# A change to a kernel

A Trainium2 kernel in raw Bass. Each change is traced through the code before it is run; then its result is given, and at the end why.

## The inputs

From the reference program:

~~~python
kernel_name = 'mk_early_fusion_d2_tok_img1024_r4_f9e221'
~~~

The reference program's inputs, by name, type and shape:

~~~text
x: float32 [64, 3, 96, 96]
txt: float32 [64, 32, 256]
L0_tok_W: float32 [256, 768]
L0_tok_b: float32 [256]
L0_tok_cls_token: float32 [1, 1, 256]
L0_tok_pos_embed: float32 [1, 37, 256]
L0_attn_Wk: float32 [256, 256]
L0_attn_bk: float32 [256]
L0_attn_Wq: float32 [256, 256]
L0_attn_bq: float32 [256]
L0_attn_Wv: float32 [256, 256]
L0_attn_bv: float32 [256]
L0_attn_Wp: float32 [256, 256]
L0_attn_bp: float32 [256]
L0_ffn_W1: float32 [1024, 256]
L0_ffn_b1: float32 [1024]
L0_ffn_W2: float32 [256, 1024]
L0_ffn_b2: float32 [256]
L1_attn_B_w: float32 [128, 256]
L1_attn_C_w: float32 [256, 128]
L1_attn_log_A: float32 [128]
L1_attn_D_param: float32 [256]
L1_ffn_router_w: float32 [256, 8]
L1_ffn_w0_kernel: float32 [8, 256, 1368]
L1_ffn_w1_kernel: float32 [8, 256, 1368]
L1_ffn_wo_kernel: float32 [8, 1368, 256]
~~~

## The kernel

This version passes the check below. Parts that the changes do not touch are left out, as marked.

~~~python
from contextlib import ExitStack
import concourse.bass as bass
from concourse import mybir
F32 = mybir.dt.float32
F32R = mybir.dt.float32r
BF16 = mybir.dt.bfloat16
U32 = mybir.dt.uint32
ALU = mybir.AluOpType
ACT = mybir.ActivationFunctionType
AX = mybir.AxisListType.X
P = 128
B = 64
# ... lines 13 to 15 left out
D = 256
KD = D // P
NTOK = B * L
SEQ = 4
T = SEQ * L
NCH = B // SEQ
TT = 92
TPC = T // TT
NTILE = NTOK // TT
G = 8
TPG = NTILE // G
GSEQ = B // G
PD = 768
KP = PD // P
GP = GSEQ * NPATCH
# ... lines 31 to 33 left out
E = 8
CAP = 140
H = 1368
HT = [(i * P, min(P, H - i * P)) for i in range(-(-H // P))]
NH = len(HT)
SLOTS = G * CAP
CHUNKS = [(0, 374), (374, 374), (748, 372)]
NJ = len(CHUNKS)
NC = CHUNKS[0][1]
ST = 3
# ... lines 44 to 50 stand in the diff
MASKED = -1e30
ROUND = 12582912.0
def slot_tiles(n):
    a = -(-n // ST)
    return [(0, a), (a, a), (2 * a, n - 2 * a)]
SMAX = slot_tiles(NC)[0][1]
def fixed(c):
    return isinstance(c, int)
def fusion_kernel(nc, patches, txt, cls, pos0, pos, tok_b, w_patch, w_k, w_q, w_vT, w_p, b_k, b_q, b_v, b_p,
                  rot_cos, rot_sin, mask, w1T, b1, w2T, b2, b_wT, c_wT, log_a, d_param, w_r,
                  w0, w1, wo, ident, upper, tokno, slotbase, revno, out):
    ctx = ExitStack()
    with ctx:
        def sem(name):
            return ctx.enter_context(nc.semaphore(name))
        def sbuf(stack, name, shape, dt=F32):
            return stack.enter_context(nc.sbuf_tensor(name, shape, dt))
        xrows = nc.dram_tensor("xrows", (NROW, ROW), F32).ap()
        idt = sbuf(ctx, "idt", [P, P])
        wst = sbuf(ctx, "wst", [P, 2 * KD, H])
        wost = sbuf(ctx, "wost", [P, NH, D])
# ... lines 72 to 83 left out
        epst = sbuf(pre, "epst", [TT, TPC])
# ... lines 85 to 107 left out
        wr = sbuf(pre, "wr", [P, KD, E])
# ... lines 109 to 157 left out
        hs = [sbuf(pre, f"hs{u}", [P, T]) for u in range(2)]
        shi = [sbuf(pre, f"shi{u}", [P, T], F32R) for u in range(2)]
        slo = [sbuf(pre, f"slo{u}", [P, T], F32R) for u in range(2)]
        lv = sbuf(pre, "lv", [TT, TPC])
        rlv = sbuf(pre, "rlv", [TT, TPC])
        rst = sbuf(pre, "rst", [TT, TPC, 6])
        rmv = sbuf(pre, "rmv", [TT, TPC, 2])
        rrstd = sbuf(pre, "rrstd", [TT, TPC])
        rnb = sbuf(pre, "rnb", [TT, TPC])
        xf = [sbuf(pre, f"xf{u}", [P, KD, T]) for u in range(2)]
        lg = sbuf(pre, "lg", [TT, TPG, E])
        r8 = [sbuf(pre, f"r8{i}", [TT, TPG, E]) for i in range(3)]
# ... lines 170 to 174 left out
        r1 = [sbuf(pre, f"r1{i}", [TT, TPG]) for i in range(3)]
        top = sbuf(pre, "top", [TT, TPG, 2])
        t2 = [sbuf(pre, f"t2{i}", [TT, TPG, 2]) for i in range(4)]
# ... lines 178 to 198 stand in the diff
        def banks(t, n, m=P):
            return t[0:m, :].rearrange("p (k n) -> p k n", k=2)[:, :, 0:n]
        def tok3(t):
# ... lines 202 to 204 left out
        wp_hi wp_lo ehi_done elo_done e_ps e_emb e_txt e_tr e_h
        bn_done mv_done ve_done mn_done rstd_done nb_done xn_done xT_done hi_done lo_done
# ... lines 207 to 213 stand in the diff
        s = {n: sem(n) for n in names}
        scattered = [s["scattered0"], s["scattered1"], s["scattered2"]]
        added = [s["added0"], s["added1"], s["added2"]]
        patch_loaded, txt_loaded, row_loaded = [s["patch0"], s["patch1"]], [s["txt0"], s["txt1"]], [s["row0"], s["row1"], s["row2"]]
        block = ctx.enter_context(nc.Block())
        def stand_alone(e):
            e.sem_inc(s["passed"], 1)
        def chunks(e, body, n, before_last=None):
# ... lines 222 to 226 left out
            if before_last:
                before_last()
# ... lines 229 to 234 stand in the diff
                body(c, c % 2, c // 2)
        def live(c, lag):
            return not fixed(c) or 0 <= c - lag < NCH
        def live_group(i, lag):
            return not fixed(i) or 0 <= i - lag < G
        def tiles(a, c, n=TPC):
            return a[:, c * n:(c + 1) * n, :] if fixed(c) else a[:, bass.ds(c * n, n), :]
        GPC = 3
# ... lines 243 to 254 left out
        zrow = wflat[:, 4096:4096 + ROW]
        tst = [wflat[:, 4400 + u * 512:4912 + u * 512].rearrange("p (k b n) -> p k b n", k=KD, b=GSEQ) for u in range(2)]
        state_ps = S[:, 0:T]
# ... lines 258 to 271 stand in the diff
            sp.dma_start(wost[0:HT[-1][1], full, :],
                         wo[one, full * P:H, :].rearrange("e p n -> (e p) n")).then_inc(s["wo_load"], 16)
        def load_rows(sp, e, j):
            c0, n = CHUNKS[j]
            a, last = slot_tiles(n)[0][1], slot_tiles(n)[2][1]
            ex = xrows.rearrange("(e r) n -> e r n", e=E)[bass.ds(e, 1)]
            sp.dma_start(gr[j][0:a, 0:2, :],
                         ex[:, c0:c0 + 2 * a, :].rearrange("e (t p) n -> (e p) t n", p=a)).then_inc(row_loaded[j], 16)
            sp.dma_start(gr[j][0:last, 2, :],
                         ex[:, c0 + 2 * a:c0 + n, :].rearrange("e p n -> (e p) n")).then_inc(row_loaded[j], 16)
        @block.sync
        def _(sp):
# ... lines 284 to 313 left out
            sp.dma_start(xrows.rearrange("(p a) n -> p a n", p=P),
                         zrow.unsqueeze(1).to_broadcast([P, NROW // P, ROW])).then_inc(s["xz_done"], 16)
            sp.wait_ge(s["xz_done"], 16)
# ... lines 317 to 341 stand in the diff
            for t in range(TPC):
                i = nc.vector.bn_stats(st[:, t, :], tiles(h, c)[:, t, :])
# ... lines 344 to 402 left out
        def add_back(dve, r, c):
            dve.wait_ge(s["res_tr"], r + 1)
            nc.vector.tensor_tensor(tiles(h, c), tiles(h, c), tok3(X), ALU.add).then_inc(s["res_added"], 1)
        def back_transpose(pe, r, n):
            pe.wait_ge(s["res_sb"], r + 1)
            pe.wait_ge(s["lo_done"], n + 1)
            for t in range(TPC):
                for k in range(KD):
                    i = nc.tensor.transpose(tok3(X)[:, t, k * P:(k + 1) * P], oT[:, k, t * TT:(t + 1) * TT], idt[:])
            i.then_inc(s["res_tr"], 1)
# ... lines 413 to 417 left out
        def _(pe):
# ... lines 419 to 573 left out
            def skip_term(c, u):
                pe.wait_ge(s["res_sb"], 2 * NCH + c)
                for m in range(KD):
                    mm3(banks(O, T)[:, m, :], dhi[:, m, :], dlo[:, m, :], xhi[u][:, m, :], xlo[u][:, m, :], True, False)
            def state_term(c, u):
                pe.wait_ge(s["s_lo"], c + 1)
                for m in range(KD):
# ... lines 581 to 605 stand in the diff
                    n = TPG - 1 - t
                    nc.tensor.matmul(before[:, t + 1:, :], ones[:], m16[:, t:t + 1, :].to_broadcast([TT, n, 2 * E]),
                                     start=False, stop=t == TPG - 2)
                for t in range(TPG):
                    i = nc.tensor.matmul(counts, ones[:], m16[:, t, 0:E], start=t == 0, stop=t == TPG - 1)
                i.then_inc(s["rt_pe"], 1)
            def ssm(c, u, half):
# ... lines 613 to 630 left out
                if u == 1 and live_group(half, ROUTE // 2):
                    if live(c, 5):
                        pe.wait_ge(s["lg_taken"], c - 4)
# ... lines 634 to 636 left out
                if live(c, 4):
                    if u == 1 and live_group(half, ROUTE // 2):
                        pe.wait_ge(s["rt"], (half - ROUTE // 2) * RT_ALL + RT_TAKEN)
# ... lines 640 to 646 stand in the diff
                    pe.wait_ge(s["gx_lo"], e * NJ + j)
                n = CHUNKS[j][1]
                for t, (a0, a) in enumerate(slot_tiles(n)):
                    for k in range(KD):
# ... lines 651 to 660 stand in the diff
                    for i, (h0, hn) in enumerate(HT):
                        if j == 0:
                            pe.wait_ge(s["w_lo"], e * NH + i + 1)
                        pe.wait_ge(s["hm_done"], q * NH + (NH + i - 1 if i else NH))
# ... lines 665 to 678 stand in the diff
                            if t == 0:
                                pe.wait_ge(s["mlo_done"], q * NH + i + 2)
                                if j == 0:
                                    pe.wait_ge(s["wo_lo"], e * NH + i + 1)
                            lh, ll = mhi[0:hn, i, a0:a0 + a], mlo[0:hn, i, a0:a0 + a]
                            nc.tensor.matmul(o, lh, wohi[0:hn, i, :], start=i == 0, stop=False)
# ... lines 685 to 691 stand in the diff
        def _(act):
            for k, half in ((slice(0, KH), s["wp_a"]), (slice(KH, KP), s["wp_b"])):
                act.dma_start(wp_st[:, k, :], w_patch[:, k, :]).then_inc(half, 16)
            act.preload_act_table_set("natural_log_exp_and_others")
            def embed_out(g):
                for c, src in enumerate((X, O)):
                    act.wait_ge(s["e_tr"], g * 2 + c + 1)
                    nc.scalar.activation(tiles(h, g * 2 + c), tok3(src), ACT.Copy).then_inc(s["e_h"], 1)
# ... lines 700 to 730 left out
            def result(r, src_done, count, bias):
                act.wait_ge(src_done, count)
                if not (fixed(r) and r == 0):
                    act.wait_ge(s["res_tr"], r)
                if bias is None:
                    i = nc.scalar.activation(oT[:], banks(O, T), ACT.Copy)
                else:
                    for m in range(KD):
                        i = nc.scalar.activation(oT[:, m, :], banks(O, T)[:, m, :], ACT.Identity, bias=bias[:, m:m + 1])
                i.then_inc(s["res_sb"], 1)
# ... lines 741 to 770 left out
            def ffn(c, u, first, last):
# ... lines 772 to 774 left out
                for f in range(KF):
# ... lines 776 to 781 left out
                    nc.scalar.activation(hhi[:, f, :], quarter[f % 4][:, 0:T], ACT.Relu,
                                         bias=b1t[:, f:f + 1]).then_inc(s["f_relu"], 1)
                    if f == 1:
                        ln_hi(act, n + 1, 1 - u)
                if last:
                    result(NCH + c - 1, s["f_down"], c * KF, b2t)
                    result(NCH + c, s["f_down"], (c + 1) * KF, b2t)
            chunks(act, ffn, NCH)
# ... lines 790 to 852 stand in the diff
                    for i, (h0, hn) in enumerate(HT):
                        act.wait_ge(s["up_ps"], q * NH + i + 1)
                        act.wait_ge(s["hm_done"], q * NH + i - 1 + NH)
                        nc.scalar.activation(gl[i % 2][0:hn, 0:n], banks((S, R)[i % 2], n, hn)[:, 0, :],
# ... lines 857 to 881 stand in the diff
        @block.vector
        def _(dve):
            nc.vector.memset(mhalf[:], -0.5).then_inc(s["set_pool"], 1)
            nc.vector.memset(epst[:], EPS).then_inc(s["set_pool"], 1)
# ... lines 886 to 888 left out
            for k in (slice(0, KH), slice(KH, KP)):
                half = 1 if k.start == 0 else 2
# ... lines 891 to 904 left out
            def place_patches(g):
# ... lines 906 to 908 left out
                for k in range(KD):
                    src = (S, R)[g % 2][:, k * 512:k * 512 + GP].rearrange("p (b n) -> p b n", b=GSEQ)
# ... lines 911 to 986 left out
            def ffn(c, u, first, last):
                n = c + NCH
                def split(f):
# ... lines 990 to 1010 left out
            full = [TT, TPG, E]
            def step(g, k, ins, after=None):
                ins.then_inc(s["rt"], 1)
                dve.wait_ge(s["rt"], g * RT_ALL + (k if after is None else after))
                return k + 1
            def less_max(g):
                k = step(g, 1, V.tensor_reduce(r1[0][:], lg[:], AX, ALU.max))
                step(g, k, V.tensor_tensor(r8[0][:], lg[:], r1[0][:].unsqueeze(2).to_broadcast(full), ALU.subtract))
            def choose(g):
                dve.wait_ge(s["rt_act"], g + 1)
                k = step(g, 3, V.tensor_reduce(r1[1][:], r8[1][:], AX, ALU.add))
                k = step(g, k, V.reciprocal(r1[2][:], r1[1][:]))
                k = step(g, k, V.tensor_tensor(r8[0][:], r8[1][:], r1[2][:].unsqueeze(2).to_broadcast(full), ALU.mult))
                for choice in range(2):
                    src = r8[0] if choice == 0 else r8[2]
# ... lines 1026 to 1028 left out
                    k = step(g, k, V.tensor_tensor(r8[1][:], r8[1][:], rev[:].unsqueeze(1).to_broadcast(full), ALU.mult))
                    k = step(g, k, V.tensor_reduce(r1[0][:], r8[1][:], AX, ALU.max))
                    k = step(g, k, V.tensor_tensor(m, r8[1][:], r1[0][:].unsqueeze(2).to_broadcast(full), ALU.is_equal))
# ... lines 1032 to 1038 stand in the diff
            def place(g):
                one = slice(g, g + 1) if fixed(g) else bass.ds(g, 1)
                k = RT_TAKEN + 1
# ... lines 1042 to 1054 left out
                k = step(g, k, V.tensor_scalar(tiles(slot, g, TPG), t2[1][:], BIG, None, ALU.add))
                assert k == RT_ALL + 1
            nc.vector.tensor_copy(rows[:, :, D], tno[:]).then_inc(s["tno_done"], 1)
# ... lines 1058 to 1077 stand in the diff
                    dve.wait_ge(s["s_ps"], c + 1)
                    if not (fixed(c) and c < 2):
                        dve.wait_ge(s["s_lo"], c - 1)
                    for b in range(SEQ):
                        bs = slice(b * L, (b + 1) * L)
# ... lines 1083 to 1095 stand in the diff
                if live(c, -2):
# ... lines 1097 to 1123 stand in the diff
                dve.wait_ge(row_loaded[j], e * 32 + 32)
                if not (fixed(e) and e == 0):
                    for t in range(ST):
                        dve.wait_ge(added[t], (e * NJ + j - NJ + 1) * 16)
                a, last = slot_tiles(CHUNKS[j][1])[0][1], slot_tiles(CHUNKS[j][1])[2][1]
                for n, ts in ((a, slice(0, 2)), (last, slice(2, 3))):
                    nc.vector.tensor_copy(tix[j][0:n, ts], gr[j][0:n, ts, D])
                    i = nc.vector.tensor_copy(gate[j][0:n, ts].unsqueeze(2), gr[j][0:n, ts, bass.ds(e + D + 1, 1)])
                i.then_inc(s["meta"], 1)
            def gx_split(j, q):
                n = CHUNKS[j][1]
# ... lines 1135 to 1145 stand in the diff
                        hn = HT[i][1]
                        dve.wait_ge(s["mhi_done"], q * NH + i + 1)
                        nc.vector.tensor_tensor(mlo[0:hn, i, 0:n], hm[i % 2][0:hn, 0:n], mhi[0:hn, i, 0:n].bitcast(F32),
                                                ALU.subtract).then_inc(s["mlo_done"], 1)
                    for i, (h0, hn) in enumerate(HT):
                        dve.wait_ge(s["mlo_done"], q * NH + max(i, 1))
                        dve.wait_ge(s["gl_done"], q * NH + i + 1)
                        nc.vector.tensor_tensor(hm[i % 2][0:hn, 0:n], gl[i % 2][0:hn, 0:n],
# ... lines 1154 to 1173 stand in the diff
        @block.gpsimd
        def _(pool):
            nc.gpsimd.memset(zrow, 0.0).then_inc(s["zero_ready"], 1)
# ... lines 1177 to 1223 left out
            def ssm(c, u, half):
                def dispatch(choice):
                    if live_group(half, SCATTER // 2):
                        g = half - SCATTER // 2
                        pool.wait_ge(s["rt"], (g + 1) * RT_ALL)
                        pool.wait_ge(s["rows_done"], g * 2 + 2)
                        for t in range(TPC):
                            k = g * TPG + (u * TPC + t)
                            pool.indirect_dma_start(out=xrows, out_offset=bass.IndirectOffsetOnAxis(slot[:, k, choice:choice + 1], 0),
                                                    in_=rows[:, k, :], in_offset=None, bounds_check=NROW - 1,
                                                    oob_is_err=False).then_inc(scattered[g // GPC], 16)
                dispatch(0)
# ... lines 1236 to 1242 stand in the diff
                    for t, (a0, a) in enumerate(slot_tiles(n)):
                        pool.wait_ge(s["y_sb"], q * ST + t + 1 + ST)
                        if j == 0 and t == 0 and not first:
                            for before_ in range(ST):
                                pool.wait_ge(added[before_], e * (NJ * 16))
                        stand_alone(pool)
                        pool.indirect_dma_start(out=out, out_offset=bass.IndirectOffsetOnAxis(tix[j][0:a, t:t + 1], 0),
                                                in_=ys[t][0:a, :], in_offset=None, bounds_check=NTOK - 1,
                                                oob_is_err=False, compute_op=ALU.add).then_inc(added[t], 16)
# ... lines 1252 to 1287 left out
        w0=a["L1_ffn_w0_kernel"], w1=a["L1_ffn_w1_kernel"], wo=a["L1_ffn_wo_kernel"],
# ... lines 1289 to 1301 left out
~~~

## The check

Each version is built for the chip and then run in the instruction-level simulator with its race detector on. The run must end, and the outputs must be finite and agree with the reference within bounds. A version can fail by a data race, a semaphore race, a deadlock, NaN or inf, wrong values, a read of memory that it has not written, or a refusal by the build. The simulator fills memory that was never written with NaN and refuses most reads of bytes that still belong to an earlier tile.

## Change 1, to the kernel above

~~~diff
--- before.py
+++ after.py
@@ -44,7 +44,7 @@
 NROW = E * SLOTS
 ROW = D + 1 + E
 BIG = 65536.0
-ROWS_PAD = 8600
+ROWS_PAD = 10080
 EPS = 1e-5
 QEPS = 1e-5
 SCALE = float(D) ** -0.5
@@ -178,21 +178,32 @@
         pad = sbuf(pre, "pad", [P, ROWS_PAD])
         rows = sbuf(pre, "rows", [TT, NTILE, ROW])
         pre.close()
-        assert 4 * 4 * KD * H <= 4 * NTILE * D, "w0 and w1, split before the rows are dispatched, fit in the place of h"
+        H_EARLY = 11
+        WL_EARLY = 9
+        mhi = sbuf(ctx, "mhi", [P, NH, NC], F32R)
+        mlo = sbuf(ctx, "mlo", [P, NH, NC], F32R)
+        wohi = sbuf(ctx, "wohi", [P, NH, D], F32R)
+        gap0 = sbuf(ctx, "gap0", [P, 1232])
+        wolo = sbuf(ctx, "wolo", [P, NH, D], F32R)
+        gap1 = sbuf(ctx, "gap1", [P, 800])
+        wlo_late = [sbuf(ctx, f"wlo{i}", [P, 2 * KD, HT[i][1]], F32R) for i in range(WL_EARLY, NH)]
+        gap2 = sbuf(ctx, "gap2", [P, 5096])
         whi = sbuf(ctx, "whi", [P, 2 * KD, H], F32R)
-        wlo = sbuf(ctx, "wlo", [P, 2 * KD, H], F32R)
-        wohi = sbuf(ctx, "wohi", [P, NH, D], F32R)
-        wolo = sbuf(ctx, "wolo", [P, NH, D], F32R)
-        gxhi = [sbuf(ctx, f"gxhi{j}", [P, KD, NC], F32R) for j in range(NJ)]
-        gxlo = [sbuf(ctx, f"gxlo{j}", [P, KD, NC], F32R) for j in range(NJ)]
-        gr = [sbuf(ctx, f"gr{j}", [SMAX, ST, ROW]) for j in range(NJ)]
-        gate = [sbuf(ctx, f"gate{j}", [SMAX, ST]) for j in range(NJ)]
-        tix = [sbuf(ctx, f"tix{j}", [SMAX, ST], U32) for j in range(NJ)]
+        wlo = [sbuf(ctx, f"wlo{i}", [P, 2 * KD, HT[i][1]], F32R) for i in range(WL_EARLY)] + wlo_late
+        gr, gate, tix, gxhi, gxlo = ([None] * NJ for _ in range(5))
+        def row_buffers(j):
+            gr[j] = sbuf(ctx, f"gr{j}", [SMAX, ST, ROW])
+            gxhi[j] = sbuf(ctx, f"gxhi{j}", [P, KD, NC], F32R)
+            gxlo[j] = sbuf(ctx, f"gxlo{j}", [P, KD, NC], F32R)
+            gate[j] = sbuf(ctx, f"gate{j}", [SMAX, ST])
+            tix[j] = sbuf(ctx, f"tix{j}", [SMAX, ST], U32)
+        row_buffers(0)
         gl = [sbuf(ctx, f"gl{i}", [P, NC]) for i in range(2)]
         hm = [sbuf(ctx, f"hm{i}", [P, NC]) for i in range(2)]
-        mhi = sbuf(ctx, "mhi", [P, NH, NC], F32R)
-        mlo = sbuf(ctx, "mlo", [P, NH, NC], F32R)
         ys = [sbuf(ctx, f"ys{i}", [SMAX, D]) for i in range(ST)]
+        gap3 = sbuf(ctx, "gap3", [P, 200])
+        row_buffers(1)
+        row_buffers(2)
         def psum(name):
             return ctx.enter_context(nc.psum_tensor(name, [P, 1024], F32))
         X, O, S, R = psum("X"), psum("O"), psum("S"), psum("R")
@@ -207,7 +218,7 @@
         k_ps q_ps v_ps zk_done zq_done rk_cos rq_cos rot_k rot_q kR_done qR_done v_done w_ps wm_done wa_done we_done wl_done
         wp_done ao_ps f_ps f_relu f_split f_down s_ps s_scan s_hi s_lo so_ps
         res_sb res_tr res_added
-        h_out rbn_done rmv_done lv_done rlv_done rrs_done rnb_done rows_done rxT_done rx_done
+        h_out_a h_out_b rbn_done rmv_done lv_done rlv_done rrs_done rnb_done rows_done rxT_done rx_done
         lg_ps lg_taken tno_done rt rt_act rt_pe scattered0 scattered1 scattered2 xz_done
         w_load wo_load w_hi w_lo wo_hi wo_lo row0 row1 row2 gx_ps gx_hi gx_lo meta
         up_ps gl_done hm_done mhi_done mlo_done y_ps y_sb added0 added1 added2""".split()
@@ -229,6 +240,7 @@
             body(n - 2, 0, False, False)
             body(n - 1, 1, False, True)
         ROUTE, SCATTER, END = 6, 8, NCH + 6
+        LAST = G - 1
         WARM = 16
         def pipeline(body, end):
             for c in range(end):
@@ -258,14 +270,19 @@
         logit_ps = S[0:TT, 512:512 + TPC * E].rearrange("p (t e) -> p t e", t=TPC)
         before = S[0:TT, 640:640 + TPG * 2 * E].rearrange("p (t e) -> p t e", e=2 * E)
         counts = S[0:TT, 768:768 + E]
+        late_logits = X[0:TT, 512:512 + TPC * E].rearrange("p (t e) -> p t e", t=TPC)
+        late_before = X[0:TT, 0:TPG * 2 * E].rearrange("p (t e) -> p t e", e=2 * E)
+        late_counts = X[0:TT, 128:128 + E]
         RT_CHOICES, RT_TAKEN, RT_ALL = 16, 18, 30
         def pair8(a):
             return a[:].rearrange("p t (c e) -> p t c e", c=2)
-        def load_expert(sp, e):
+        def load_up(sp, e):
             one = bass.ds(e, 1)
             for i, w in enumerate((w0, w1)):
                 sp.dma_start(wst[:, i * KD:(i + 1) * KD, :],
                              w[one].rearrange("e (k p) h -> (e p) k h", p=P)).then_inc(s["w_load"], 16)
+        def load_down(sp, e):
+            one = bass.ds(e, 1)
             full = NH - 1
             sp.dma_start(wost[:, 0:full, :],
                          wo[one, 0:full * P, :].rearrange("e (t p) n -> (e p) t n", p=P)).then_inc(s["wo_load"], 16)
@@ -317,25 +334,40 @@
             sp.wait_ge(s["set_dve"], 3)
             sp.wait_ge(s["set_pe"], 2)
             sp.wait_ge(s["quant"], 2 + 6 * KF)
-            load_expert(sp, 0)
-            with sp.Fori(0, NCH) as c:
+            load_up(sp, 0)
+            load_down(sp, 0)
+            out_tiles = out.rearrange("(t p) n -> p t n", p=TT)
+            with sp.Fori(0, H_EARLY) as c:
                 sp.wait_ge(s["res_added"], c + (2 * NCH + 1))
-                sp.dma_start(out.rearrange("(t p) n -> p t n", p=TT)[:, bass.ds(c * TPC, TPC), :],
-                             tiles(h, c)).then_inc(s["h_out"], 16)
-            sp.wait_ge(s["h_out"], 16 * NCH)
-            sp.wait_ge(s["rt"], G * RT_ALL)
+                sp.dma_start(out_tiles[:, bass.ds(c * TPC, TPC), :], tiles(h, c)).then_inc(s["h_out_a"], 16)
+            sp.wait_ge(scattered[0], 16 * 2 * TPG * GPC)
+            load_rows(sp, 0, 0)
+            for c in range(H_EARLY, NCH):
+                sp.wait_ge(s["res_added"], c + (2 * NCH + 1))
+                sp.dma_start(out_tiles[:, c * TPC:(c + 1) * TPC, :], tiles(h, c)).then_inc(s["h_out_b"], 16)
+            sp.wait_ge(scattered[1], 16 * 2 * TPG * GPC)
+            load_rows(sp, 0, 1)
+            sp.wait_ge(s["w_lo"], NH)
+            load_up(sp, 1)
+            sp.wait_ge(scattered[2], 16 * 2 * TPG * (G - 2 * GPC))
+            load_rows(sp, 0, 2)
+            sp.wait_ge(s["wo_lo"], NH)
+            load_down(sp, 1)
             for j in range(NJ):
-                sp.wait_ge(scattered[j], 16 * 2 * TPG * min(GPC, G - GPC * j))
-                load_rows(sp, 0, j)
-            with sp.Fori(0, E - 1) as e:
+                sp.wait_ge(s["gx_ps"], j + 1)
+                sp.wait_ge(s["meta"], j + 1)
+                load_rows(sp, 1, j)
+            with sp.Fori(1, E - 1) as e:
                 sp.wait_ge(s["w_lo"], e * NH + NH)
+                load_up(sp, e + 1)
                 sp.wait_ge(s["wo_lo"], e * NH + NH)
-                load_expert(sp, e + 1)
+                load_down(sp, e + 1)
                 for j in range(NJ):
                     sp.wait_ge(s["gx_ps"], e * NJ + j + 1)
                     sp.wait_ge(s["meta"], e * NJ + j + 1)
                     load_rows(sp, e + 1, j)
-            sp.wait_ge(s["h_out"], 16 * NCH)
+            sp.wait_ge(s["h_out_a"], 16 * H_EARLY)
+            sp.wait_ge(s["h_out_b"], 16 * (NCH - H_EARLY))
             for t in range(ST):
                 sp.wait_ge(added[t], 16 * NJ * E)
         def ln_stats(dve, n, c):
@@ -581,25 +613,25 @@
                     ms = slice(m * P, (m + 1) * P)
                     i = mm3(banks(O, T)[:, m, :], chi[:, ms], clo[:, ms], shi[u][:], slo[u][:], False, True)
                 i.then_inc(s["so_ps"], 1)
-            def router_transpose(c):
+            def router_transpose(c, dst=R):
                 pe.wait_ge(s["rows_done"], c + 1)
                 if not (fixed(c) and c == 0):
                     pe.wait_ge(s["rx_done"], c)
                 for t in range(TPC):
                     for k in range(KD):
-                        i = nc.tensor.transpose(banks(R, T)[:, k, t * TT:(t + 1) * TT],
+                        i = nc.tensor.transpose(banks(dst, T)[:, k, t * TT:(t + 1) * TT],
                                                 tiles(rows, c)[:, t, k * P:(k + 1) * P], idt[0:TT, 0:TT])
                 i.then_inc(s["rxT_done"], 1)
-            def logits(c, u):
+            def logits(c, u, dst=logit_ps):
                 pe.wait_ge(s["rx_done"], c + 1)
                 if not (fixed(c) and c == 0):
                     pe.wait_ge(s["lg_taken"], c)
                 for t in range(TPC):
                     for k in range(KD):
-                        i = nc.tensor.matmul(logit_ps[:, t, :], xf[u][:, k, t * TT:(t + 1) * TT], wr[:, k, :],
+                        i = nc.tensor.matmul(dst[:, t, :], xf[u][:, k, t * TT:(t + 1) * TT], wr[:, k, :],
                                              start=k == 0, stop=k == KD - 1)
                 i.then_inc(s["lg_ps"], 1)
-            def count_tokens(g):
+            def count_tokens(g, before=before, counts=counts):
                 pe.wait_ge(s["rt"], g * RT_ALL + RT_CHOICES)
                 nc.tensor.matmul(before, up[:], m16[:], start=True, stop=False)
                 for t in range(TPG - 1):
@@ -640,7 +672,7 @@
                     logits(c - 4, u)
                 if live(c, 3):
                     router_transpose(c - 3)
-            pipeline(ssm, END)
+            pipeline(ssm, NCH)
             def gx_transpose(e, j, first):
                 pe.wait_ge(row_loaded[j], e * 32 + 32)
                 if not first:
@@ -651,10 +683,36 @@
                         i = nc.tensor.transpose(banks(X, n)[:, k, a0:a0 + a], gr[j][0:a, t, k * P:(k + 1) * P],
                                                 idt[0:a, 0:a])
                 i.then_inc(s["gx_ps"], 1)
-            pe.wait_ge(s["rt"], G * RT_ALL)
+            R0 = 2 * NCH
             pe.sem_inc(s["y_ps"], 1)
+            state_term(NCH - 1, 1)
+            pe.wait_ge(s["res_added"], R0 + NCH - 2)
             gx_transpose(0, 0, True)
-            def expert(e, last):
+            logits(NCH - 4, 0)
+            router_transpose(NCH - 3)
+            pe.wait_ge(s["gx_lo"], 1)
+            back_transpose(pe, R0 + NCH - 2, 3 * NCH - 1)
+            pe.wait_ge(s["lg_taken"], NCH - 3)
+            def late(i):
+                if i == 0:
+                    pe.wait_ge(s["res_added"], R0 + NCH - 1)
+                    back_transpose(pe, R0 + NCH - 1, 3 * NCH - 1)
+                    pe.wait_ge(s["rx_done"], NCH - 2)
+                elif i == 1:
+                    pe.wait_ge(s["res_added"], R0 + NCH)
+                    count_tokens(LAST - 2, late_before, late_counts)
+                    logits(NCH - 3, 1, late_logits)
+                    pe.wait_ge(s["res_sb"], R0 + NCH)
+                    router_transpose(NCH - 2, O)
+                elif i == 3:
+                    logits(NCH - 2, 0, late_logits)
+                    router_transpose(NCH - 1, O)
+                elif i == 5:
+                    logits(NCH - 1, 1, late_logits)
+                elif i == 6:
+                    pe.wait_ge(s["rt"], (LAST - 2) * RT_ALL + RT_TAKEN)
+                    count_tokens(LAST - 1, late_before, late_counts)
+            def expert(e, last, first=False):
                 for j, (_, n) in enumerate(CHUNKS):
                     q = e * NJ + j
                     pe.wait_ge(s["gx_lo"], q + 1)
@@ -665,14 +723,29 @@
                         for w in range(2):
                             for k in range(KD):
                                 ins = mm3(banks((S, R)[i % 2], n, hn)[:, w, :], whi[:, w * KD + k, h0:h0 + hn],
-                                          wlo[:, w * KD + k, h0:h0 + hn], gxhi[j][:, k, 0:n], gxlo[j][:, k, 0:n],
+                                          wlo[i][:, w * KD + k, :], gxhi[j][:, k, 0:n], gxlo[j][:, k, 0:n],
                                           k == 0, k == KD - 1)
                         ins.then_inc(s["up_ps"], 1)
-                    if j < NJ - 1:
-                        gx_transpose(e, j + 1, False)
-                    elif not last:
-                        gx_transpose(e + 1, 0, False)
+                        if first and j == 0:
+                            late(i)
+                    def next_rows():
+                        if j < NJ - 1:
+                            gx_transpose(e, j + 1, False)
+                        elif not last:
+                            gx_transpose(e + 1, 0, False)
+                    if not first:
+                        next_rows()
                     for t, (a0, a) in enumerate(slot_tiles(n)):
+                        if first and j == 0 and t == 0:
+                            pe.wait_ge(s["rx_done"], NCH)
+                        if first and j == 0 and t == 1:
+                            pe.wait_ge(s["rt"], (LAST - 1) * RT_ALL + RT_TAKEN)
+                            count_tokens(LAST, late_before, late_counts)
+                        if first and t == 2:
+                            if j == 0:
+                                pe.wait_ge(s["rt"], LAST * RT_ALL + RT_TAKEN)
+                                pe.wait_ge(s["lg_taken"], NCH)
+                            next_rows()
                         pe.wait_ge(s["y_sb"], q * ST + (ST, ST - 1, ST + 1)[t])
                         o = O[0:a, (t % 2) * 512:(t % 2) * 512 + D]
                         for i, (h0, hn) in enumerate(HT):
@@ -685,7 +758,8 @@
                             nc.tensor.matmul(o, lh, wolo[0:hn, i, :], start=False, stop=False)
                             ins = nc.tensor.matmul(o, ll, wohi[0:hn, i, :], start=False, stop=i == NH - 1)
                         ins.then_inc(s["y_ps"], 1)
-            with pe.Fori(0, E - 1) as e:
+            expert(0, False, True)
+            with pe.Fori(1, E - 1) as e:
                 expert(e, False)
             expert(E - 1, True)
         @block.scalar
@@ -790,63 +864,103 @@
             def split_w(e, i):
                 h0, hn = HT[i]
                 nc.scalar.activation(whi[:, :, h0:h0 + hn], wst[:, :, h0:h0 + hn], ACT.Copy).then_inc(s["w_hi"], 1)
+            def rows_rstd(c):
+                act.wait_ge(s["rmv_done"], c + 1)
+                nc.scalar.activation(rlv[:], rmv[:, :, 1], ACT.Ln, bias=epst[:, 0:1]).then_inc(s["rlv_done"], 1)
+                act.wait_ge(s["rlv_done"], c + 1)
+                nc.scalar.activation(rrstd[:], rlv[:], ACT.Exp, scale=-0.5).then_inc(s["rrs_done"], 1)
+            def take_xf(c, u, src=R):
+                act.wait_ge(s["rxT_done"], c + 1)
+                if c > 1:
+                    act.wait_ge(s["lg_ps"], c - 1)
+                nc.scalar.activation(xf[u][:], banks(src, T), ACT.Copy).then_inc(s["rx_done"], 1)
+            def exp_logits(g):
+                act.wait_ge(s["rt"], g * RT_ALL + 2)
+                nc.scalar.activation(r8[1][:], r8[0][:], ACT.Exp).then_inc(s["rt_act"], 1)
+            def norm_rows(c):
+                act.wait_ge(s["rnb_done"], c + 1)
+                for t in range(TPC):
+                    i = nc.scalar.activation(tiles(rows, c)[:, t, 0:D], tiles(h, c)[:, t, :], ACT.Identity,
+                                             scale=rrstd[:, t:t + 1], bias=rnb[:, t:t + 1])
+                i.then_inc(s["rows_done"], 1)
             def ssm(c, u, half):
                 n = c + 2 * NCH
                 if live(c, -1):
                     ln_hi(act, n + 1, 1 - u)
                 if live(c, 3):
-                    act.wait_ge(s["rmv_done"], c - 2)
-                    nc.scalar.activation(rlv[:], rmv[:, :, 1], ACT.Ln, bias=epst[:, 0:1]).then_inc(s["rlv_done"], 1)
-                    act.wait_ge(s["rlv_done"], c - 2)
-                    nc.scalar.activation(rrstd[:], rlv[:], ACT.Exp, scale=-0.5).then_inc(s["rrs_done"], 1)
+                    rows_rstd(c - 3)
                 if live(c, 4):
-                    act.wait_ge(s["rxT_done"], c - 3)
-                    if not (fixed(c) and c < 6):
-                        act.wait_ge(s["lg_ps"], c - 5)
-                    nc.scalar.activation(xf[u][:], banks(R, T), ACT.Copy).then_inc(s["rx_done"], 1)
-                if live(c, 0):
-                    act.wait_ge(s["s_scan"], c + 1)
-                    if not (fixed(c) and c < 2):
-                        act.wait_ge(s["so_ps"], c - 1)
-                    nc.scalar.activation(shi[u][:], hs[u][:], ACT.Copy).then_inc(s["s_hi"], 1)
+                    take_xf(c - 4, u)
+                act.wait_ge(s["s_scan"], c + 1)
+                if c >= 2:
+                    act.wait_ge(s["so_ps"], c - 1)
+                nc.scalar.activation(shi[u][:], hs[u][:], ACT.Copy).then_inc(s["s_hi"], 1)
                 if live(c, 1):
                     result(2 * NCH + c - 1, s["so_ps"], c, None)
                 if live(c, -2):
                     ln_rstd_act(act, n + 2)
                 if u == 0 and live_group(half, ROUTE // 2):
-                    g = half - ROUTE // 2
-                    act.wait_ge(s["rt"], g * RT_ALL + 2)
-                    nc.scalar.activation(r8[1][:], r8[0][:], ACT.Exp).then_inc(s["rt_act"], 1)
+                    exp_logits(half - ROUTE // 2)
                 if live(c, 3):
-                    act.wait_ge(s["rnb_done"], c - 2)
-                    for t in range(TPC):
-                        i = nc.scalar.activation(tiles(rows, c - 3)[:, t, 0:D], tiles(h, c - 3)[:, t, :], ACT.Identity,
-                                                 scale=rrstd[:, t:t + 1], bias=rnb[:, t:t + 1])
-                    i.then_inc(s["rows_done"], 1)
+                    norm_rows(c - 3)
                 if live(c, -2):
                     ln_norm_act(act, n + 2, c + 2)
-                if fixed(c) and c == NCH + 3:
-                    act.wait_ge(s["h_out"], 16 * NCH)
-                    act.wait_ge(s["rmv_done"], NCH)
+                if c == 1:
                     act.wait_ge(s["w_load"], 32)
-                    for i in range(NH // 2):
+                if 1 <= c <= 4:
+                    for i in range(3 * c - 3, min(3 * c, NH)):
                         split_w(0, i)
-                if fixed(c) and c == NCH + 4:
-                    for i in range(NH // 2, NH):
-                        split_w(0, i)
-            pipeline(ssm, END)
-            act.wait_ge(s["rt"], G * RT_ALL)
+            pipeline(ssm, NCH)
             act.sem_inc(s["y_sb"], ST)
-            act.wait_ge(s["gx_ps"], 1)
-            nc.scalar.activation(gxhi[0][:, :, 0:CHUNKS[0][1]], banks(X, CHUNKS[0][1]), ACT.Copy).then_inc(s["gx_hi"], 1)
-            def expert(e, last):
+            def take_gx(j, q):
+                n = CHUNKS[j][1]
+                act.wait_ge(s["gx_ps"], q + 1)
+                nc.scalar.activation(gxhi[j][:, :, 0:n], banks(X, n), ACT.Copy).then_inc(s["gx_hi"], 1)
+            def split_wo(i):
+                hn = HT[i][1]
+                nc.scalar.activation(wohi[0:hn, i, :], wost[0:hn, i, :], ACT.Copy).then_inc(s["wo_hi"], 1)
+            rows_rstd(NCH - 3)
+            take_xf(NCH - 4, 0)
+            take_gx(0, 0)
+            result(2 * NCH + NCH - 1, s["so_ps"], NCH, None)
+            exp_logits(LAST - 2)
+            norm_rows(NCH - 3)
+            take_xf(NCH - 3, 1)
+            rows_rstd(NCH - 2)
+            norm_rows(NCH - 2)
+            rows_rstd(NCH - 1)
+            def late(i):
+                if i == 0:
+                    norm_rows(NCH - 1)
+                elif i == 1:
+                    take_xf(NCH - 2, 0, O)
+                elif i == 3:
+                    exp_logits(LAST - 1)
+                    take_xf(NCH - 1, 1, O)
+                elif i == 8:
+                    exp_logits(LAST)
+                if i == 5:
+                    act.wait_ge(s["wo_load"], 32)
+                    act.wait_ge(s["h_out_b"], 16 * (NCH - H_EARLY))
+                if i >= 5:
+                    for w in range(2 * i - 10, min(2 * i - 8, NH)):
+                        split_wo(w)
+            def expert(e, last, first=False):
                 for j, (_, n) in enumerate(CHUNKS):
                     q = e * NJ + j
                     def hidden_hi(i):
                         hn = HT[i][1]
                         act.wait_ge(s["hm_done"], q * NH + i + 1 + NH)
                         nc.scalar.activation(mhi[0:hn, i, 0:n], hm[i % 2][0:hn, 0:n], ACT.Copy).then_inc(s["mhi_done"], 1)
-                    if j == 0:
+                    def weigh(t):
+                        a0, a = slot_tiles(n)[t]
+                        act.wait_ge(s["y_ps"], q * ST + t + 2)
+                        act.wait_ge(s["meta"], q + 1)
+                        if not (fixed(q) and q == 0):
+                            act.wait_ge(added[t], q * 16)
+                        nc.scalar.activation(ys[t][0:a, :], O[0:a, (t % 2) * 512:(t % 2) * 512 + D], ACT.Copy,
+                                             scale=gate[j][0:a, t:t + 1]).then_inc(s["y_sb"], 1)
+                    if j == 0 and not first:
                         act.wait_ge(s["wo_load"], e * 32 + 32)
                     if j == NJ - 1 and not last:
                         act.wait_ge(s["w_load"], e * 32 + 64)
@@ -857,25 +971,25 @@
                                              ACT.Gelu_apprx_tanh).then_inc(s["gl_done"], 1)
                         if i == 0:
                             act.wait_ge(s["y_ps"], q * ST + 1)
+                            if first and j == 0:
+                                act.wait_ge(s["h_out_a"], 16 * H_EARLY)
                         if i:
                             hidden_hi(i - 1)
-                        if j == 0:
-                            nc.scalar.activation(wohi[0:hn, i, :], wost[0:hn, i, :], ACT.Copy).then_inc(s["wo_hi"], 1)
+                        if first and j == 0:
+                            late(i)
+                        elif j == 0:
+                            split_wo(i)
                         if j == NJ - 1 and not last:
                             split_w(e + 1, i)
                     hidden_hi(NH - 1)
+                    if first:
+                        weigh(0)
+                        weigh(1)
                     if not (last and j == NJ - 1):
-                        nn = CHUNKS[(j + 1) % NJ][1]
-                        act.wait_ge(s["gx_ps"], q + 2)
-                        nc.scalar.activation(gxhi[(j + 1) % NJ][:, :, 0:nn], banks(X, nn), ACT.Copy).then_inc(s["gx_hi"], 1)
-                    for t, (a0, a) in enumerate(slot_tiles(n)):
-                        act.wait_ge(s["y_ps"], q * ST + t + 2)
-                        act.wait_ge(s["meta"], q + 1)
-                        if not (fixed(q) and q == 0):
-                            act.wait_ge(added[t], q * 16)
-                        nc.scalar.activation(ys[t][0:a, :], O[0:a, (t % 2) * 512:(t % 2) * 512 + D], ACT.Copy,
-                                             scale=gate[j][0:a, t:t + 1]).then_inc(s["y_sb"], 1)
-            expert(0, False)
+                        take_gx((j + 1) % NJ, q + 1)
+                    for t in range(2 if first else 0, ST):
+                        weigh(t)
+            expert(0, False, True)
             with act.Fori(1, E - 1) as e:
                 expert(e, False)
             expert(E - 1, True)
@@ -1032,7 +1146,7 @@
                     if choice == 0:
                         k = step(g, k, V.scalar_tensor_tensor(r8[2][:], m, 0.0, r8[0][:], ALU.is_equal, ALU.mult))
                 assert k == RT_CHOICES + 1
-            def take_counts(g):
+            def take_counts(g, before=before, counts=counts):
                 dve.wait_ge(s["rt_pe"], g + 1)
                 k = step(g, RT_CHOICES + 1, V.tensor_scalar(cnt[:, 0, :], counts, float(CAP), None, ALU.min))
                 step(g, k, V.tensor_copy(p16[:], before))
@@ -1058,20 +1172,38 @@
             def split_w(e, i):
                 h0, hn = HT[i]
                 dve.wait_ge(s["w_hi"], e * NH + i + 1)
-                nc.vector.tensor_tensor(wlo[:, :, h0:h0 + hn], wst[:, :, h0:h0 + hn],
+                nc.vector.tensor_tensor(wlo[i][:], wst[:, :, h0:h0 + hn],
                                         whi[:, :, h0:h0 + hn].bitcast(F32), ALU.subtract).then_inc(s["w_lo"], 1)
-            EARLY = 3
+            def rows_stats(c):
+                dve.wait_ge(s["res_added"], 2 * NCH + c + 1)
+                stand_alone(dve)
+                for t in range(TPC):
+                    i = nc.vector.bn_stats(rst[:, t, :], tiles(h, c)[:, t, :])
+                i.then_inc(s["rbn_done"], 1)
+                if c:
+                    dve.wait_ge(s["rnb_done"], c)
+                dve.wait_ge(s["rbn_done"], c + 1)
+                stand_alone(dve)
+                for t in range(TPC):
+                    i = nc.vector.bn_aggr(rmv[:, t, :], rst[:, t, :])
+                i.then_inc(s["rmv_done"], 1)
+            def rows_nb(c):
+                dve.wait_ge(s["rrs_done"], c + 1)
+                if c:
+                    dve.wait_ge(s["rows_done"], c)
+                nc.vector.scalar_tensor_tensor(rnb[:], rmv[:, :, 0], -1.0, rrstd[:], ALU.mult,
+                                               ALU.mult).then_inc(s["rnb_done"], 1)
+            def take_logits(c, src=logit_ps):
+                half = c % 2
+                dve.wait_ge(s["lg_ps"], c + 1)
+                nc.vector.tensor_copy(lg[:, half * TPC:(half + 1) * TPC, :], src).then_inc(s["lg_taken"], 1)
             def ssm(c, u, half):
                 n = c + 2 * NCH
                 g = half - ROUTE // 2
                 if live(c, -2):
                     ln_stats(dve, n + 2, c + 2)
                 if live(c, 3):
-                    dve.wait_ge(s["rrs_done"], c - 2)
-                    if c > 3:
-                        dve.wait_ge(s["rows_done"], c - 3)
-                    nc.vector.scalar_tensor_tensor(rnb[:], rmv[:, :, 0], -1.0, rrstd[:], ALU.mult,
-                                                   ALU.mult).then_inc(s["rnb_done"], 1)
+                    rows_nb(c - 3)
                 if live(c, -1):
                     ln_lo(dve, n + 1, 1 - u)
                 if live(c, 0):
@@ -1083,13 +1215,10 @@
                         i = nc.vector.tensor_tensor_scan(hs[u][:, bs], at[:], state_ps[:, bs], 0.0, ALU.mult, ALU.add)
                     i.then_inc(s["s_scan"], 1)
                 if live(c, 5):
-                    dve.wait_ge(s["lg_ps"], c - 4)
-                    nc.vector.tensor_copy(lg[:, (1 - u) * TPC:(2 - u) * TPC, :], logit_ps).then_inc(s["lg_taken"], 1)
+                    take_logits(c - 5)
                 if u == 0 and live_group(half, ROUTE // 2):
                     dve.wait_ge(s["lg_taken"], c - 4)
                     less_max(g)
-                    if fixed(c) and c == NCH + 4:
-                        split_w(0, 0)
                 if live(c, 0):
                     dve.wait_ge(s["s_hi"], c + 1)
                     nc.vector.tensor_tensor(slo[u][:], hs[u][:], shi[u][:].bitcast(F32), ALU.subtract).then_inc(s["s_lo"], 1)
@@ -1097,27 +1226,16 @@
                     ln_nb_dve(dve, n + 2)
                 if live(c, 2):
                     add_back(dve, 2 * NCH + c - 2, c - 2)
-                if fixed(c) and c == NCH + 5:
-                    for i in range(1, EARLY):
-                        split_w(0, i)
                 if u == 1 and live_group(half, ROUTE // 2):
                     take_counts(g)
                 if live(c, 2):
-                    dve.wait_ge(s["res_added"], 2 * NCH + c - 1)
-                    stand_alone(dve)
-                    for t in range(TPC):
-                        i = nc.vector.bn_stats(rst[:, t, :], tiles(h, c - 2)[:, t, :])
-                    i.then_inc(s["rbn_done"], 1)
-                    if not (fixed(c) and c == 2):
-                        dve.wait_ge(s["rnb_done"], c - 2)
-                    dve.wait_ge(s["rbn_done"], c - 1)
-                    stand_alone(dve)
-                    for t in range(TPC):
-                        i = nc.vector.bn_aggr(rmv[:, t, :], rst[:, t, :])
-                    i.then_inc(s["rmv_done"], 1)
+                    rows_stats(c - 2)
                 if live_group(half, ROUTE // 2):
                     (choose, place)[u](g)
-            pipeline(ssm, END)
+                if 2 <= c <= 4:
+                    for i in range(3 * c - 6, 3 * c - 3):
+                        split_w(0, i)
+            pipeline(ssm, NCH)
             dve.sem_inc(s["hm_done"], NH)
             dve.sem_inc(s["mlo_done"], 1)
             def take_meta(e, j):
@@ -1135,11 +1253,51 @@
                 dve.wait_ge(s["gx_hi"], q + 1)
                 nc.vector.tensor_tensor(gxlo[j][:, :, 0:n], banks(X, n), gxhi[j][:, :, 0:n].bitcast(F32),
                                         ALU.subtract).then_inc(s["gx_lo"], 1)
-            for i in range(EARLY, NH):
-                split_w(0, i)
+            def split_wo(e, i):
+                hn = HT[i][1]
+                dve.wait_ge(s["wo_hi"], e * NH + i + 1)
+                nc.vector.tensor_tensor(wolo[0:hn, i, :], wost[0:hn, i, :], wohi[0:hn, i, :].bitcast(F32),
+                                        ALU.subtract).then_inc(s["wo_lo"], 1)
+            rows_nb(NCH - 3)
+            take_logits(NCH - 5)
+            less_max(LAST - 2)
             gx_split(0, 0)
-            take_meta(0, 0)
-            def expert(e, last):
+            take_logits(NCH - 4)
+            add_back(dve, 3 * NCH - 2, NCH - 2)
+            rows_stats(NCH - 2)
+            choose(LAST - 2)
+            rows_nb(NCH - 2)
+            add_back(dve, 3 * NCH - 1, NCH - 1)
+            rows_stats(NCH - 1)
+            rows_nb(NCH - 1)
+            def late(i):
+                if i == 1:
+                    take_counts(LAST - 2, late_before, late_counts)
+                    place(LAST - 2)
+                elif i == 2:
+                    take_logits(NCH - 3, late_logits)
+                    less_max(LAST - 1)
+                    dve.wait_ge(s["so_ps"], NCH)
+                    split_w(0, WL_EARLY)
+                elif i == 3:
+                    split_w(0, WL_EARLY + 1)
+                    take_meta(0, 0)
+                elif i == 4:
+                    take_logits(NCH - 2, late_logits)
+                    choose(LAST - 1)
+                elif i == 6:
+                    take_logits(NCH - 1, late_logits)
+                elif i == 7:
+                    take_counts(LAST - 1, late_before, late_counts)
+                    place(LAST - 1)
+                elif i == 8:
+                    less_max(LAST)
+                elif i == 9:
+                    choose(LAST)
+                if i >= 5:
+                    for w in range(2 * i - 10, min(2 * i - 8, NH)):
+                        split_wo(0, w)
+            def expert(e, last, first=False):
                 for j, (_, n) in enumerate(CHUNKS):
                     q = e * NJ + j
                     def hidden_lo(i):
@@ -1154,20 +1312,23 @@
                                                 banks((S, R)[i % 2], n, hn)[:, 1, :], ALU.mult).then_inc(s["hm_done"], 1)
                         if i:
                             hidden_lo(i - 1)
-                        if j == 0:
-                            dve.wait_ge(s["wo_hi"], e * NH + i + 1)
-                            nc.vector.tensor_tensor(wolo[0:hn, i, :], wost[0:hn, i, :], wohi[0:hn, i, :].bitcast(F32),
-                                                    ALU.subtract).then_inc(s["wo_lo"], 1)
+                        if first and j == 0:
+                            late(i)
+                        elif j == 0:
+                            split_wo(e, i)
                         if j == NJ - 1 and not last:
                             split_w(e + 1, i)
                     hidden_lo(NH - 1)
+                    if first and j == 0:
+                        take_counts(LAST, late_before, late_counts)
+                        place(LAST)
                     if j < NJ - 1:
                         gx_split(j + 1, q + 1)
                         take_meta(e, j + 1)
                     elif not last:
                         gx_split(0, q + 1)
                         take_meta(e + 1, 0)
-            expert(0, False)
+            expert(0, False, True)
             with dve.Fori(1, E - 1) as e:
                 expert(e, False)
             expert(E - 1, True)
@@ -1236,7 +1397,8 @@
                 dispatch(1)
             for c in range(END + 2):
                 ssm(c, c % 2, c // 2)
-            pool.wait_ge(s["h_out"], 16 * NCH)
+            pool.wait_ge(s["h_out_a"], 16 * H_EARLY)
+            pool.wait_ge(s["h_out_b"], 16 * (NCH - H_EARLY))
             def expert(e, first):
                 for j, (_, n) in enumerate(CHUNKS):
                     q = e * NJ + j
~~~

### Trace

1. The diff, hunk by hunk.
- ROWS_PAD goes from 8600 to 10080, so `rows` moves up by 5920 bytes.
- SBUF after `pre.close()` is laid out again: mhi, mlo, wohi, gap0, wolo, gap1, late wlo, gap2, whi, early wlo, one set of row buffers, gl, hm, ys, gap3, two more sets.
- `h_out` becomes `h_out_a` and `h_out_b`; `LAST` is added.
- Late PSUM views are added in X: logits in bank 1, before and counts in bank 0. `load_expert` becomes `load_up` and `load_down`.
- SP: h is stored in 11 and then 5 chunks, with a row load between them.
- PE: the destinations of transposes, logits and counts become arguments; the pipeline stops at NCH; a straight tail and `late(i)` follow; expert 0 is peeled.
- ACT: helpers, weight splits at c = 1..4, a tail, `late(i)`, and `weigh` reordered for the first expert.
- DVE: helpers, splits at c = 2..4, a tail, `late(i)`, and `take_counts` with arguments.
- Pool: waits on both h_out semaphores.

2. Space. The printed permanent buffers are idt 512, wst 21888 and wost 11264, which is 33664 bytes. After `pre.close()`: mhi and mlo 32912, wohi 11264, gap0 4928, wolo 11264, gap1 3200, late wlo 2048 + 1408, gap2 20384, whi 21888, early wlo 18432. The three row sets take 3 × 9188 = 27564, gl and hm 5984, ys 3072, gap3 800. That is 165148, and 198812 with the permanent buffers, below about 212,800. The `pre` total depends on omitted declarations and cannot be formed.

3. Does the new layout overwrite h too soon? The old assert suggests that h begins `pre`; its declaration is left out. With TPC = 3 (consistent with CAP and TT), a chunk of h is 3072 bytes and 11 chunks are 33792. mhi and mlo end at 32912. ACT waits `h_out_a >= 16 * H_EARLY` at i = 0, before `hidden_hi(0)` at i = 1, and mlo follows mhi_done. wohi ends at 44176, in chunk 14; its first write, at i = 5, follows `h_out_b >= 80`. wolo follows wo_hi. This closes for h; what else lies below wolo and whi is left out.

4. Weight splits. ACT splits tiles 0-2, 3-5, 6-8 and 9-10 at c = 1, 2, 3, 4. DVE takes 0-2, 3-5 and 6-8 at c = 2, 3, 4, each after w_hi, and tiles 9 and 10 at late(2) and late(3). PE needs w_lo 10 at i = 9 and 11 at i = 10. SP waits `w_lo >= NH` before overwriting wst. The counts close.

5. Row loads. `scattered[0]` and `scattered[1]` need 16·2·TPG·3 each and `scattered[2]` needs 16·2·TPG·2, matching groups 0-2, 3-5 and 6-7. The exact base of rows needs omitted lines, so the overlay is undecided; no load precedes its own group set's scatter.

6. State of the counters when the three pipelines stop after c = 15:
- ACT calls `norm_rows(c - 3)` for c = 3..15, chunks 0..12, so rows_done = 13.
- PE calls `router_transpose(c - 3)`, chunks 0..12, so rxT_done reaches 13. `logits(c - 4)` reaches chunk 11, so lg_ps = 12.
- ACT calls `result(2 * NCH + c - 1, ...)`; the last r is 46, so res_sb = 47.
- DVE calls `add_back(dve, 2 * NCH + c - 2, ...)`; the last r is 45, so res_added = 46.
The PE call of back_transpose inside ssm is left out. The tail issues r = 46 and late(0) issues r = 47, each signalling once. X must be free after res_added 46 for the row transpose. Both match a pipeline that ended at r = 45, with res_tr = 46.

7. PE tail: `state_term(NCH - 1, 1)` raises so_ps to 16. `res_added >= 46` is met by DVE at c = 15. `gx_transpose(0, 0, True)` waits for row_loaded[0], whose SP path needs only groups 0-2 and raises gx_ps to 1. `logits(12, 0)` needs rx_done 13, supplied by ACT `take_xf(12, 0)`, and lg_taken 12, supplied by DVE `take_logits(11)`. All reachable.

8. Next on PE is `router_transpose(NCH - 3)`, so c = 13, and its first line is `pe.wait_ge(s["rows_done"], c + 1)`, that is rows_done >= 14. By step 6 the value is 13. The fourteenth increment is `norm_rows(13)`. Does ACT reach it?

9. ACT tail in order: `rows_rstd(13)` waits rmv_done 14, met by DVE at c = 15. `take_xf(12, 0)` waits rxT_done 13 and lg_ps 11, met. `take_gx(0, 0)` waits gx_ps 1, met. Then comes `result(2 * NCH + NCH - 1, s["so_ps"], NCH, None)`, r = 47. so_ps 16 is met. The second wait is `act.wait_ge(s["res_tr"], r)`, res_tr >= 47; r is fixed and nonzero, so the wait is not skipped. Only after it come `exp_logits(LAST - 2)` and `norm_rows(NCH - 3)`.

10. Who raises res_tr from 46 to 47? `back_transpose(pe, R0 + NCH - 2, 3 * NCH - 1)`, r = 46. It stands on PE after `router_transpose(NCH - 3)` and `pe.wait_ge(s["gx_lo"], 1)`. PE waits for rows_done 14 before it can issue that transpose, while ACT waits for res_tr 47 before it can issue norm_rows(13). The queues execute waits in program order, and no other engine increments either semaphore in printed code. That is a cycle.

11. Could DVE break it? DVE runs `rows_nb(13)`, `take_logits(11)`, `less_max(5)`, `gx_split(0, 0)` and `take_logits(12)`, then stops in `add_back(dve, 46, ...)` on res_tr >= 47. It gives rnb_done 14 and gx_lo 1, but neither releases ACT or PE. The old body did not close this ring as long as its back transpose stood before the router transpose, which is the last call of the PE body, and ACT also called result before writing rows. The tail reverses the PE side only.

12. Could the omitted ssm lines have issued r = 46 already? Then the tail would issue it twice, and X would hold an unread result when gx_transpose overwrites it, since PE waits only for res_added 46. The printed tail and DVE's `add_back(dve, 3 * NCH - 2, NCH - 2)` contradict that reading.

13. Remaining places, briefly. late_before and late_counts share X bank 0 while late_logits is in bank 1; count_tokens(5) follows res_added 48, so X is then drained. Routing into O follows res_sb 48. In the first expert, ACT weighs tiles 0 and 1 before take_gx while PE calls next_rows at t = 2; those match. Pool waits on both halves before it accumulates into out. None of this is reached.

14. Ranking: the PE/ACT cycle of steps 8 to 10 is independent of timing and is met before the first expert. The undecided overlays depend on omitted declarations. The forecast is a hang, with PE on rows_done 14, ACT on res_tr 47 and DVE on res_tr 47.

Verdict before the run: it deadlocks (chance of passing: 5 in 100).

### Result

The version failed with a data race.

~~~text
RaceCondition: Single-core race (core 0)
READ(lg) without proper synchronization with prior op WRITE(lg) which is DVE instruction #1122, but this READ is only synchronized with DVE instructions through #1120.
Prior Instruction I-9185 : DVE TensorCopy wait:S[lg_ps]>=12 out=[dt.float32@lg_set+24:[[48, 92], [1, 24]]] in=[dt.float32@S_set+512:[[1024, 92], [1, 24]]]  update:S[lg_taken]++1
Current Instruction I-9186 : DVE TensorReduce out=[dt.float32@r10_set:[[6, 92], [1, 6]]] in=[dt.float32@lg_set:[[48, 92], [8, 6], [1, 8]]] op=AluOpType.max axis=AxisListType.X  update:S[rt]++1
~~~

## Trying a fix

DVE #1122 is `take_logits(NCH - 5)`, writing tiles 3-5 of `lg` (`lg_set+24`); the next instruction is the reduction of `less_max(LAST - 2)` over all of `lg`. It carries no wait and is ordered only through #1120, and queue order does not make the write visible. In `ssm` a wait on `lg_taken` stands between the two; the change's straight tail omits it. Needed: `lg_taken` of 12, `NCH - 4`, before the reduction. The same wait is missing in `late(2)` (14); `late(8)` gets 16 too, though routing steps stand between. Putting it at the callers leaves the shared helpers alone. Steps 8 to 10 of the trace also hold: `norm_rows(NCH - 3)` must precede `result` on ACT, or PE and ACT wait for each other.

~~~diff
--- before.py
+++ after.py
@@ -923,7 +923,7 @@
             take_xf(NCH - 4, 0)
             take_gx(0, 0)
+            norm_rows(NCH - 3)
             result(2 * NCH + NCH - 1, s["so_ps"], NCH, None)
             exp_logits(LAST - 2)
-            norm_rows(NCH - 3)
             take_xf(NCH - 3, 1)
             rows_rstd(NCH - 2)
@@ -1261,4 +1261,5 @@
             rows_nb(NCH - 3)
             take_logits(NCH - 5)
+            dve.wait_ge(s["lg_taken"], NCH - 4)
             less_max(LAST - 2)
             gx_split(0, 0)
@@ -1277,4 +1278,5 @@
                 elif i == 2:
                     take_logits(NCH - 3, late_logits)
+                    dve.wait_ge(s["lg_taken"], NCH - 2)
                     less_max(LAST - 1)
                     dve.wait_ge(s["so_ps"], NCH)
@@ -1292,4 +1294,5 @@
                     place(LAST - 1)
                 elif i == 8:
+                    dve.wait_ge(s["lg_taken"], NCH)
                     less_max(LAST)
                 elif i == 9:
~~~

Each new wait asks for an increment that an earlier instruction of the same queue makes, so none can hang. With `norm_rows(NCH - 3)` first, ACT needs only `rnb_done` 14, which DVE gives at the start of its tail; `rows_done` 14 then frees PE, whose back transpose frees `result`. No count or address changes. The main risk is an overlay or a race later in expert 0 that the first fault hid, since its declarations are partly left out. Chance of passing: 66 in 100.

The patched version passed the check.

The run confirms that the patched version passes; it was not run on a chip. It cures the race. No run tested the ACT hunk alone, so the cycle is not shown by a run. "must precede" is too strong: on PE, `router_transpose(NCH - 3)` moved behind the back transpose would also open the ring. `exp_logits(LAST - 2)` still waits behind `result`. The wait before `less_max(LAST)` adds nothing that the routing steps lacked.

## Why change 1 failed

The deciding rule is in the Trainium skill's Vector page: DVE's DRAIN does not make a same-engine read-after-write safe, and stale tails were measured on trn2 between two adjacent ops. A chip is therefore exposed too; whether this shape reads stale was not run. Before the change, `dve.wait_ge(s["lg_taken"], c - 4)` in `ssm` stood before each `less_max(g)`.

The trace in hindsight. Step 11 passed over the place. It lists "`rows_nb(13)`, `take_logits(11)`, `less_max(5)`" only as calls on the way to `add_back`, and does not ask what orders the last two. Step 1 names the DVE tail but not the wait that it lacks. `step` waits only after the reduce, so comparing the `ssm` call site with the tail would have shown the gap.

Step 14 ranked the cycle first but did not look for a fault in front of it, so its forecast and the verdict name a hang where the run ended in a data race. DVE reaches `less_max(5)` before it blocks in `add_back`, so the race is earlier.

The cycle of steps 8 to 10 follows from the printed waits if the PE lines left out of `ssm` do not issue the back transpose for r = 46, which step 12 infers from the printed tail. The failing run stopped before the cycle could show.

To carry over. When a helper's calls are moved out of a loop body into a straight tail, check that each wait which stood at the old call site, outside the helper, also stands at every new one where the accesses it ordered still conflict, or that another wait or an explicit drain there gives the same order, as the routing steps do before `less_max(LAST)`. This includes waits between two adjacent instructions on DVE.
